# A change to a kernel

A Trainium2 kernel in raw Bass. Each change is traced through the code before it is run; then its result is given, and at the end why.

## The inputs

From the reference program:

~~~python
kernel_name = 'mk_xattn_ffn_d1_seqx_r2_5da952'
~~~

The reference program's inputs, by name, type and shape:

~~~text
x: float32 [16, 512, 512]
ctx_2048: float32 [16, 512, 1024]
mask_BxS2_if0: int32 [16, 512]
L0_xattn_W_in: float32 [512, 512]
L0_xattn_b_in: float32 [512]
L0_xattn_g_res: float32 [512]
L0_xattn_g_init: float32 [1024]
L0_ffn_W_r: float32 [512, 512]
L0_ffn_W_k: float32 [512, 512]
L0_ffn_W_v: float32 [512, 512]
L0_ffn_mu_r: float32 [512]
L0_ffn_mu_k: float32 [512]
~~~

## The kernel

This version passes the check below. Parts that the changes do not touch are left out, as marked.

~~~python
import math
from contextlib import ExitStack
import numpy as np
import concourse.bass as bass
from concourse import mybir
F32 = mybir.dt.float32
F32R = mybir.dt.float32r
BF16 = mybir.dt.bfloat16
I32 = mybir.dt.int32
U32 = mybir.dt.uint32
ALU = mybir.AluOpType
ACT = mybir.ActivationFunctionType
P = 128
LN_EPS = 1e-5
RMS_EPS = 1e-5
EPSILON = 0.001
RING = 3
class Batch:
    def __init__(self, q, off):
        self.q, self.off = q + off // RING if isinstance(q, int) else q, off
        if isinstance(q, int):
            self.off = off % RING
        self.fixed = isinstance(q, int)
        self.slot = off % RING
    def number(self):
        return self.q * RING + self.off
    def plus(self, n):
        return Batch(self.q, self.off + n)
    def round(self):
        return self.q + self.off // RING
    def exists(self, count):
        return not self.fixed or 0 <= self.number() < count
def reached(eng, semaphore, batch, per_batch, done):
    value = batch.number() * per_batch + done
    if isinstance(value, int) and value <= 0:
        return
    eng.wait_ge(semaphore, value)
def hold(eng, passed):
    eng.sem_inc(passed, 1)
def batches(eng, iteration, count):
    rounds = (count - 4) // RING
    for n in range(-1, 1):
        iteration(Batch(0, n))
    with eng.Fori(0, rounds) as q:
        for off in range(1, RING + 1):
            iteration(Batch(q, off))
    for n in range(rounds * RING + 1, count):
        iteration(Batch(0, n))
def decay_powers():
    one = np.float32(1.0)
    dt = np.float32(-math.log(-math.expm1(float(np.float32(-EPSILON)))))
    a = np.float32(math.exp(-float(dt)))
    powers = [one]
    while powers[-1] * a > np.finfo(np.float32).tiny:
        powers.append(powers[-1] * a)
    return [float(p) for p in powers]
def build(nc, x, x_turned, ctx, patch_lens, w_in, b_in, g_res, g_init, w_r, w_k, w_v, mu_r, mu_k, out):
    B, S, D = x.shape
    DG = ctx.shape[2]
    C = D // P
    T = S // P
    H16, W32 = 16, 32
    LAST = B - 1
    SCAN = 3
# ... lines 65 to 67 left out
    with ExitStack() as stack:
        def sb(name, shape, dt=F32):
            return stack.enter_context(nc.sbuf_tensor(name, shape, dt))
        def sem(name):
            return stack.enter_context(nc.semaphore(name))
        def sems(names):
            return [sem(name) for name in names.split()]
        bank = [stack.enter_context(nc.psum_tensor(f"bank{i}", [P, 512], F32)) for i in range(8)]
        mask_rows = nc.dram_tensor("mask_rows", [B, S], F32, kind="Internal").ap()
        s_rows = nc.dram_tensor("s_rows", [S, D], F32, kind="Internal").ap()
# ... lines 78 to 88 left out
        patch_of = sb("patch_of", [P, B, T], U32)
        wt_hi = [sb(f"w{n}_hi", [P, C, D], F32R) for n in "irkv"]
        wt_lo = [sb(f"w{n}_lo", [P, C, D], F32R) for n in "irkv"]
        WIN, WR, WK, WV = range(4)
        ring = [sb(f"ring{i}", [P, T, D]) for i in range(RING)]
        xt = sb("xt", [P, C, S])
        xt_hi, xt_lo = sb("xt_hi", [P, C, S], F32R), sb("xt_lo", [P, C, S], F32R)
        normed = sb("normed", [P, T, D])
        xk_hi, xk_lo = sb("xk_hi", [P, C, S], F32R), sb("xk_lo", [P, C, S], F32R)
        xr_hi, xr_lo = sb("xr_hi", [P, C, S], F32R), sb("xr_lo", [P, C, S], F32R)
        gate = sb("gate", [P, T, D])
        scratch = sb("scratch", [P, 4, S])
        ctx_rows = sb("ctx_rows", [P, DG])
# ... lines 102 to 119 left out
        def f32(ap):
            return ap.bitcast(F32)
        staged = [gate, turned[:, :, 1:S + 1], ring[2], gate]
        lens_loaded, bias_loaded, g_ctx_loaded, mus_loaded, g_loaded = sems("lens_loaded bias_loaded g_ctx_loaded mus_loaded g_loaded")
        w_loaded = [sem(f"w_loaded{i}") for i in range(4)]
        x_loaded = [sem(f"x_loaded{i}") for i in range(RING)]
        xt_loaded, ctx_loaded = sems("xt_loaded ctx_loaded")
        half_ready, ident_ready, average_ready, counts_ready, decay_ready, decay_hi_ready, decay_lo_ready = sems(
            "half_ready ident_ready average_ready counts_ready decay_ready decay_hi_ready decay_lo_ready")
        zero_ready, ones_ready, zeros_ready, s_zeroed, g_ready, mus_ready = sems("zero_ready ones_ready zeros_ready s_zeroed g_ready mus_ready")
        pad_ready, plug_step, index_turned, hots_ready, mask_counted, mask_copied, mask_stored, mask_loaded = sems(
            "pad_ready plug_step index_turned hots_ready mask_counted mask_copied mask_stored mask_loaded")
        plug_turned, patches_ready, table_ready = sems("plug_turned patches_ready table_ready")
        g_applied, w_averaged, w_centred = sems("g_applied w_averaged w_centred")
        w_hi_ready, w_lo_ready = ([sem(f"w{n}_{part}_ready") for n in "irkv"] for part in ("hi", "lo"))
        bn_a_done, mv_a_done, v_a_done, rs_a_done, first_half_read = sems("bn_a_done mv_a_done v_a_done rs_a_done first_half_read")
        xt_hi_ready, xt_lo_ready, proj_done, x2_ready = sems("xt_hi_ready xt_lo_ready proj_done x2_ready")
        bn_c_done, mv_c_done, ms_c_done, v_c_done, rs_c_done = sems("bn_c_done mv_c_done ms_c_done v_c_done rs_c_done")
        u_ready, u_hi_ready, u_lo_ready, s_done, s_copied, s_stored, patch_picked, dep_added = sems(
            "u_ready u_hi_ready u_lo_ready s_done s_copied s_stored patch_picked dep_added")
        far_loaded, far_bn, far_mv, far_ms, far_v, far_rs, far_u, far_u_hi, far_u_lo = sems(
            "far_loaded far_bn far_mv far_ms far_v far_rs far_u far_u_hi far_u_lo")
        far_carried, far_s, far_copied, far_stored, far_over = sems("far_carried far_s far_copied far_stored far_over")
        bn_b_done, mv_b_done, v_b_done, rs_b_done, yn_ready, yn_turned, yt_ready = sems(
            "bn_b_done mv_b_done v_b_done rs_b_done yn_ready yn_turned yt_ready")
        carried, mixed, mix_hi_ready, mix_lo_ready = sems("carried mixed mix_hi_ready mix_lo_ready")
        r_done, gate_ready, k_done, relu_ready, square_ready, ka_hi_ready, ka_lo_ready = sems(
            "r_done gate_ready k_done relu_ready square_ready ka_hi_ready ka_lo_ready")
        v_done, gated, out_ready = sems("v_done gated out_ready")
        stored = [sem(f"stored{t}") for t in range(T)]
        dve_passed, pool_passed = sems("dve_passed pool_passed")
        def tile(t):
            return slice(t * P, (t + 1) * P)
        def is_first(b, n=0):
            return b.fixed and b.number() == n
        def is_last(b):
            return b.fixed and b.number() == LAST
        def ka(b):
            return (xt_hi, xt_lo) if is_last(b) else (xr_hi, xr_lo)
        def scan_bank(b):
            return bank[4 + SCAN if is_first(b, 1) else SCAN]
        def first_bank(b, t):
            return bank[4 + t if is_first(b) else t]
        def mix_row(b, i):
            return (1 - i // C if is_last(b) else i // C), i % C
        x_rows = x.rearrange("b (t p) d -> b p t d", p=P)
        xt_rows = x_turned.rearrange("b (c p) s -> b p c s", p=P)
        out_rows = out.rearrange("b (t p) d -> b p t d", p=P)
        def far_count(eng, b):
            n = b.number()
            return (eng.value_load(far_table[0:1, bass.ds(n, 1)], min_val=0, max_val=1),
                    eng.value_load(far_table[0:1, bass.ds(n + B, 1)], min_val=0, max_val=B - 1))
        SHIFTS = [1 << k for k in range(S.bit_length() - 1)]
        PAD = S // 2
        INDEX_STEP = len(SHIFTS) + 4
        PLUG_STEP = INDEX_STEP + 3 + 2
        block = stack.enter_context(nc.Block())
        @block.sync
        def _(sp):
            def load_w(w, rows):
                sp.dma_start(staged[w][:, :, :], rows.rearrange("(c p) d -> p c d", p=P)).then_inc(w_loaded[w], 16)
            def load_x(b):
                sp.dma_start(ring[b.slot][:, :, :], x_rows[b.number()]).then_inc(x_loaded[b.slot], 16)
            def load_xt(b):
                sp.dma_start(xt[:, :, :], xt_rows[b.number()]).then_inc(xt_loaded, 16)
            def load_ctx(b):
                sp.dma_start(ctx_rows[:, :], ctx[b.number(), 0:P, :]).then_inc(ctx_loaded, 16)
            sp.dma_start(lens[0][:, PAD:PAD + S], patch_lens).then_inc(lens_loaded, 16)
            load_w(WIN, w_in)
            load_xt(Batch(0, 0))
            load_ctx(Batch(0, 0))
            load_x(Batch(0, 0))
            load_w(WR, w_r)
            sp.wait_ge(mask_copied, 1)
            sp.dma_start(mask_rows.rearrange("b (h w) -> h b w", w=W32),
                         mask.rearrange("h (b w) -> h b w", w=W32)).then_inc(mask_stored, 16)
            sp.wait_ge(mask_stored, 16)
            sp.dma_start(mask_b, mask_rows).then_inc(mask_loaded, 16)
            reached(sp, xt_lo_ready, Batch(0, 0), 2, 2)
            load_xt(Batch(0, 1))
            reached(sp, s_stored, Batch(0, 0), 16, 16)
            load_x(Batch(0, 1))
            reached(sp, far_over, Batch(0, 0), 1, 1)
            load_ctx(Batch(0, 1))
            reached(sp, dep_added, Batch(0, 0), T * 16, T * 16)
            load_w(WK, w_k)
            sp.wait_ge(w_lo_ready[WIN], C)
            load_w(WV, w_v)
            def iteration(b):
                new = b.plus(2)
                if new.exists(B) and not is_first(new, 1):
                    reached(sp, dep_added, new.plus(-1), T * 16, T * 16)
                    reached(sp, xt_lo_ready, new.plus(-1), 2, 2)
                    load_xt(new)
                    reached(sp, out_ready, b.plus(-1), T, T)
                    if is_first(new, 2):
                        sp.wait_ge(w_lo_ready[WK], C)
                    load_x(new)
                    reached(sp, far_over, new.plus(-1), 1, 1)
                    load_ctx(new)
                if b.exists(B):
                    for t in range(T):
                        reached(sp, out_ready, b, T, t + 1)
                        sp.dma_start(out_rows[b.number(), :, t, :], gate[:, t, :]).then_inc(stored[t], 16)
            batches(sp, iteration, B)
            for t in range(T):
                sp.wait_ge(stored[t], 16 * B)
        @block.gpsimd
        def _(pool):
            nc.gpsimd.memset(scanned[:, :], 0.0).then_inc(zeros_ready, 1)
            for n in range(2):
                nc.gpsimd.memset(lens[n][:, 0:PAD], 0).then_inc(pad_ready, 1)
            nc.gpsimd.memset(half[:, :], -0.5).then_inc(half_ready, 1)
            nc.gpsimd.memset(average[:, :], 1.0 / D).then_inc(average_ready, 1)
            nc.gpsimd.memset(ident[:, :], 0.0).then_inc(ident_ready, 1)
            pool.wait_ge(ident_ready, 1)
            nc.gpsimd.affine_select(out=ident[:, :], in_=ident[:, :], compare_op=ALU.not_equal, fill=1.0, base=0,
                                    pattern=[[-1, P]], channel_multiplier=1).then_inc(ident_ready, 1)
            nc.gpsimd.iota(count_i[:, :], pattern=[[1, W32]], base=0, channel_multiplier=0).then_inc(counts_ready, 1)
            def make_decay():
                nc.gpsimd.memset(decay[:, :, :], 0.0).then_inc(decay_ready, 1)
                steps = 1
                for k, value in enumerate(powers):
                    for which, base in ((0, 0), (1, P)):
                        pool.wait_ge(decay_ready, max(steps - 1, 1))
                        nc.gpsimd.affine_select(out=decay[:, which, :], in_=decay[:, which, :],
                                                compare_op=ALU.not_equal, fill=value, base=base - k,
                                                pattern=[[1, P]], channel_multiplier=-1).then_inc(decay_ready, 1)
                        steps += 1
            def root_a(b):
                reached(pool, v_a_done, b, 1, 1)
                reached(pool, x2_ready, b.plus(-1), T, T)
                nc.gpsimd.tensor_tensor(rs_a[:, :, 0], v_a[:, b.slot, :], half[:, :], ALU.pow).then_inc(rs_a_done, 1)
            def root_b(b):
                reached(pool, v_b_done, b, 1, 1)
                reached(pool, yn_ready, b.plus(-1), T, T)
                nc.gpsimd.tensor_tensor(rs_b[:, :, 0], v_b[:, :, 0], half[:, :], ALU.pow).then_inc(rs_b_done, 1)
            def root_c(b):
                reached(pool, v_c_done, b, 1, 1)
                reached(pool, u_ready, b.plus(-1), 1, 1)
                nc.gpsimd.tensor_tensor(rs_c[:, :], v_c[:, 1:2], half[:, 0:1], ALU.pow).then_inc(rs_c_done, 1)
            def far(b):
                n = far_count(pool, b)
                with pool.If(n[0] > 0):
                    for c in range(1, T):
                        done = n[1] * (T - 1) + c
                        if c == 1:
                            reached(pool, u_ready, b, 1, 1)
                        else:
                            pool.wait_ge(far_u, done - 1)
                        hold(pool, pool_passed)
                        pool.dma_start(ctx_rows[:, :], ctx[b.number(), c * P:(c + 1) * P, :]).then_inc(far_loaded, 16)
                        pool.wait_ge(far_v, done)
                        nc.gpsimd.tensor_tensor(rs_c[:, :], v_c[:, 1:2], half[:, 0:1], ALU.pow).then_inc(far_rs, 1)
                        pool.wait_ge(far_copied, done)
                        hold(pool, pool_passed)
                        pool.dma_start(s_rows[c * P:(c + 1) * P, :],
                                       far_scanned[:, :]).then_inc(far_stored, 16)
                        pool.wait_ge(far_stored, done * 16)
                        hold(pool, pool_passed)
            def add_patches(b):
# ... lines 281 to 288 left out
                for t in range(T):
                    pool.indirect_dma_start(ring[b.slot][:, t, :], None, s_rows[:, :],
                                            bass.IndirectOffsetOnAxis(ap=patch_now[:, t:t + 1], axis=0),
                                            compute_op=ALU.add).then_inc(dep_added, 16)
            def iteration(b):
                nxt, new = b.plus(1), b.plus(2)
# ... lines 295 to 321 left out
        def _(pe):
            def product(where, lhs_hi, lhs_lo, rhs_hi, rhs_lo, start, stop):
                nc.tensor.matmul(where, lhs_hi, rhs_hi, start=start, stop=False)
                nc.tensor.matmul(where, lhs_hi, rhs_lo, start=False, stop=False)
                return nc.tensor.matmul(where, lhs_lo, rhs_hi, start=False, stop=stop)
            def project_tile(b, t, c):
                last = product(first_bank(b, t)[:, :], xt_hi[:, c, tile(t)], xt_lo[:, c, tile(t)],
                               wt_hi[WIN][:, c, :], wt_lo[WIN][:, c, :], c == 0, c == C - 1)
                if c == C - 1:
                    last.then_inc(proj_done, 1)
                elif is_first(b) and c == C // 2 - 1 and t == T - 1:
                    last.then_inc(first_half_read, 1)
            def project(b):
                for t in range(T):
                    reached(pe, yt_ready, b.plus(-1), T, t + 1)
                    if t == 0:
                        reached(pe, xt_lo_ready, b, 2, 2)
                    for c in range(C):
                        project_tile(b, t, c)
            def scan(b):
                reached(pe, u_lo_ready, b, 1, 1)
                product(scan_bank(b)[:, :], decay_hi[:, 0, :], decay_lo[:, 0, :], u_hi[:, :], u_lo[:, :],
                        True, True).then_inc(s_done, 1)
            def far(b):
                n = far_count(pe, b)
                with pe.If(n[0] > 0):
                    for c in range(1, T):
                        done = n[1] * (T - 1) + c
                        if c > 1:
                            pe.wait_ge(far_copied, done - 1)
                        else:
                            reached(pe, s_copied, b, 1, 1)
                        product(scan_bank(b)[:, :], decay_hi[:, 1, :], decay_lo[:, 1, :], u_hi[:, :], u_lo[:, :],
                                True, False).then_inc(far_carried, 1)
                        pe.wait_ge(far_u_lo, done)
                        product(scan_bank(b)[:, :], decay_hi[:, 0, :], decay_lo[:, 0, :], u_hi[:, :], u_lo[:, :],
                                False, True).then_inc(far_s, 1)
            def gate_product(b):
                order = [(t, c) for t in range(T) for c in range(C)]
                if is_first(b):
                    order = [(t, c) for c in range(C) for t in range(T)]
                for t, c in order:
                    if c == 0:
                        reached(pe, gated, b.plus(-1), T, t + 1)
                    if t == 0:
                        reached(pe, mix_lo_ready, b, 2 * C, c + 1 + (C if is_last(b) else 0))
                        if is_first(b):
                            pe.wait_ge(w_lo_ready[WR], C)
                    last = product(bank[4 + t][:, :], xr_hi[:, c, tile(t)], xr_lo[:, c, tile(t)],
                                   wt_hi[WR][:, c, :], wt_lo[WR][:, c, :], c == 0, c == C - 1)
                    if c == C - 1:
                        last.then_inc(r_done, 1)
            def key_product(b):
                for m in range(C):
                    if is_first(b):
                        pe.wait_ge(w_lo_ready[WK], C)
                    if is_last(b):
                        reached(pe, yt_ready, b, T, T)
                    else:
                        reached(pe, x2_ready, b.plus(1), T, m + 1)
                    for c in range(C):
                        if m == 0:
                            reached(pe, mix_lo_ready, b, 2 * C, c + 1 + (0 if is_last(b) else C))
                        last = product(bank[m][:, :], wt_hi[WK][:, c, tile(m)], wt_lo[WK][:, c, tile(m)],
                                       xk_hi[:, c, :], xk_lo[:, c, :], c == 0, c == C - 1)
                    last.then_inc(k_done, 1)
            def value_product(b, t, first, last):
                ka_hi, ka_lo = ka(b)
                if first == 0:
                    reached(pe, gate_ready, b, T, t + 1)
                    if is_first(b) and t == 0:
                        pe.wait_ge(w_lo_ready[WV], C)
                for m in range(first, last):
                    if t == 0:
                        reached(pe, ka_lo_ready, b, C, m + 1)
                    done = product(bank[4 + t][:, :], ka_hi[:, m, tile(t)], ka_lo[:, m, tile(t)],
                                   wt_hi[WV][:, m, :], wt_lo[WV][:, m, :], m == 0, m == C - 1)
                if last == C:
                    done.then_inc(v_done, 1)
            def turn(b):
                for t in range(T):
                    reached(pe, yn_ready, b, T, t + 1)
                    if b.plus(-1).exists(B):
                        reached(pe, relu_ready, b.plus(-1), C, t + 1)
                    if t == SCAN and b.plus(1).exists(B):
                        reached(pe, s_copied, b.plus(1), 1, 1)
                        reached(pe, far_over, b.plus(1), 1, 1)
                    for c in range(C):
                        last = nc.tensor.transpose(first_bank(b, t)[:, tile(c)], normed[:, t, c * P:(c + 1) * P],
                                                   ident[:, :])
                    last.then_inc(yn_turned, 1)
            def iteration(b):
                nxt, new = b.plus(1), b.plus(2)
                if is_first(nxt):
                    first_steps(new)
                    return
                if nxt.exists(B) and not is_first(nxt, 1):
                    project(nxt)
                if b.exists(B) and not is_last(b):
                    gate_product(b)
                    key_product(b)
                    if is_last(nxt):
                        turn(nxt)
                    value_product(b, 0, 0, C - 1)
                    value_product(b, 1, 0, C - 1)
                    value_product(b, 0, C - 1, C)
                    value_product(b, 1, C - 1, C)
                if is_last(b):
                    key_product(b)
                    gate_product(b)
                    for t in range(T):
                        value_product(b, t, 0, C)
                if new.exists(B):
                    scan(new)
                    far(new)
                if b.exists(B) and not is_last(b):
                    for t in range(2, T):
                        value_product(b, t, 0, C)
                if nxt.exists(B) and not is_last(nxt):
                    turn(nxt)
            def first_steps(b):
                reached(pe, far_over, b.plus(-1), 1, 1)
                for c in range(C):
                    reached(pe, xt_lo_ready, b, 2, c // 2 + 1)
                    for t in range(T - 1):
                        project_tile(b, t, c)
                reached(pe, x2_ready, b.plus(-1), T, T)
                scan(b)
                far(b)
                turn(b.plus(-1))
                for c in range(C):
                    project_tile(b, T - 1, c)
            def average_chunk(c):
                pe.wait_ge(g_applied, c + 1)
                return nc.tensor.matmul(bank[2][:, :], average[:, :], staged[WIN][:, c, :], start=c == 0, stop=c == C - 1)
            pe.wait_ge(average_ready, 1)
            for c in range(C // 2):
                average_chunk(c)
            pe.wait_ge(ident_ready, 2)
            pe.wait_ge(plug_step, INDEX_STEP)
            for j in range(T):
                last = nc.tensor.transpose(bank[1][:, j * B:(j + 1) * B], index_f[:, tile(j)], ident[0:B, 0:B])
            last.then_inc(index_turned, 1)
            for c in range(C // 2, C):
# ... lines 466 to 468 left out
            for n in range(B):
                for j in range(T):
                    last = nc.tensor.matmul(bank[0][0:H16, n * W32:(n + 1) * W32], high_hot[:, j * B + n, :],
                                            low_hot[:, j * B + n, :], start=j == 0, stop=j == T - 1)
            last.then_inc(mask_counted, 1)
            pe.wait_ge(decay_lo_ready, 1)
            scan(Batch(0, 0))
            for c in range(C):
                reached(pe, xt_lo_ready, Batch(0, 0), 2, c // 2 + 1)
                pe.wait_ge(w_lo_ready[WIN], c + 1)
                for t in range(T):
                    project_tile(Batch(0, 0), t, c)
                    if c == 0 and t == 1:
                        pe.wait_ge(plug_step, PLUG_STEP)
                        for j in range(T):
                            nc.tensor.transpose(bank[0][:, j * B:(j + 1) * B], plug_b[:, tile(j)], ident[0:B, 0:B])
                        nc.tensor.matmul(bank[1][0:1, 0:B], plug_b[:, S - 1:S], ident[0:B, 0:B], start=True,
                                         stop=True).then_inc(plug_turned, 1)
                if c == 2:
# ... lines 488 to 491 left out
        def _(act):
            def copy(to, of):
                return nc.scalar.activation(to, of, ACT.Copy)
            def weight_hi(w):
                for c in range(C):
                    if w == WIN:
                        act.wait_ge(w_centred, c + 1)
                    else:
                        act.wait_ge(w_loaded[w], 16)
                    copy(wt_hi[w][:, c, :], staged[w][:, c, :]).then_inc(w_hi_ready[w], 1)
            def x_hi(b, n):
                reached(act, xt_loaded, b, 16, 16)
                if is_first(b, 1) and n == 0:
                    act.wait_ge(first_half_read, 1)
                else:
                    reached(act, proj_done, b.plus(-1), T, T)
                copy(xt_hi[:, 2 * n:2 * n + 2, :], xt[:, 2 * n:2 * n + 2, :]).then_inc(xt_hi_ready, 1)
            def u_high(b):
                reached(act, u_ready, b, 1, 1)
                reached(act, far_over, b.plus(-1), 1, 1)
                reached(act, s_done, b.plus(-1), 1, 1)
                copy(u_hi[:, :], u[:, :]).then_inc(u_hi_ready, 1)
            def store_scan(b):
                reached(act, s_copied, b, 1, 1)
                reached(act, dep_added, b.plus(-1), T * 16, T * 16)
                act.dma_start(s_rows[0:P, :], scanned[:, :]).then_inc(s_stored, 16)
            def carry(b, i):
                which, c = mix_row(b, i)
                if i >= 2:
                    reached(act, mixed, b, 2 * C, i - 1)
                nc.scalar.activation(scratch[:, i % 2, :], turned[:, c, 0:S], ACT.Copy,
                                     scale=mus[:, 2 + which, c:c + 1]).then_inc(carried, 1)
# ... lines 524 to 540 left out
            def gates(b):
                for t in range(T):
                    reached(act, r_done, b, T, t + 1)
                    reached(act, stored[t], b, 16, 0)
                    if is_first(b):
                        act.wait_ge(w_lo_ready[WV], C)
                    nc.scalar.activation(gate[:, t, :], bank[4 + t][:, :], ACT.Sigmoid).then_inc(gate_ready, 1)
            def squares(b):
                for m in range(C):
                    reached(act, k_done, b, C, m + 1)
                    if m == 0:
                        reached(act, mix_lo_ready, b, 2 * C, 2 * C)
                    if m >= 2:
                        reached(act, ka_lo_ready, b, C, m - 1)
                    nc.scalar.activation(scratch[:, m % 2, :], bank[m][:, :], ACT.Relu).then_inc(relu_ready, 1)
                    reached(act, relu_ready, b, C, m + 1)
                    nc.scalar.activation(scratch[:, 2 + m % 2, :], scratch[:, m % 2, :], ACT.Square).then_inc(square_ready, 1)
                    reached(act, square_ready, b, C, m + 1)
                    copy(ka(b)[0][:, m, :], scratch[:, 2 + m % 2, :]).then_inc(ka_hi_ready, 1)
            def turned_out(b):
                for t in range(T):
                    reached(act, yn_turned, b, T, t + 1)
                    if t == 0:
                        reached(act, mix_lo_ready, b.plus(-1), 2 * C, 2 * C)
                        if is_first(b):
                            act.wait_ge(w_lo_ready[WR], C)
                    copy(turned[:, :, 1 + t * P:1 + (t + 1) * P],
                         first_bank(b, t)[:, :].rearrange("p (c n) -> p c n", c=C)).then_inc(yt_ready, 1)
# ... lines 569 to 611 left out
            for n in range(1, T):
                act.dma_start(s_rows[tile(n), :], scanned[:, :]).then_inc(s_zeroed, 16)
            act.wait_ge(g_loaded, 16)
            act.wait_ge(w_loaded[WIN], 16)
# ... lines 616 to 631 left out
        def _(dve):
            steps = [0]
            def step(instruction):
                instruction.then_inc(plug_step, 1)
                steps[0] += 1
                dve.wait_ge(plug_step, steps[0])
            def low(to, whole, high):
                return nc.vector.tensor_tensor(to, whole, high, ALU.subtract)
            def u_low(b):
                reached(dve, u_hi_ready, b, 1, 1)
                low(u_lo[:, :], u[:, :], f32(u_hi[:, :])).then_inc(u_lo_ready, 1)
            def scan_out(b):
                reached(dve, s_done, b, 1, 1)
                reached(dve, s_stored, b, 16, 0)
                nc.vector.tensor_tensor(scanned[:, :], scan_bank(b)[:, :], bias[:, :], ALU.add).then_inc(s_copied, 1)
            def x_lo(b, n):
                reached(dve, xt_hi_ready, b, 2, n + 1)
                low(xt_lo[:, 2 * n:2 * n + 2, :], xt[:, 2 * n:2 * n + 2, :],
                    f32(xt_hi[:, 2 * n:2 * n + 2, :])).then_inc(xt_lo_ready, 1)
            def weight_lo(w, first=0, last=C):
                for c in range(first, last):
                    dve.wait_ge(w_hi_ready[w], c + 1)
                    low(wt_lo[w][:, c, :], staged[w][:, c, :], f32(wt_hi[w][:, c, :])).then_inc(w_lo_ready[w], 1)
            def add_out(b, t):
                reached(dve, gated, b, T, t + 1)
                nc.vector.tensor_tensor(gate[:, t, :], gate[:, t, :], ring[b.slot][:, t, :], ALU.add).then_inc(out_ready, 1)
            def statistics_a(b, t):
                dve.wait_ge(x_loaded[b.slot], (b.round() + 1) * 16)
                nc.vector.bn_stats(bn_a[:, t, :], ring[b.slot][:, t, :]).then_inc(bn_a_done, 1)
            def stats_a(b, first=0):
                for t in range(first, T):
                    statistics_a(b, t)
                reached(dve, bn_a_done, b, T, T)
                hold(dve, dve_passed)
                for t in range(T):
                    nc.vector.bn_aggr(mv_a[:, t, :], bn_a[:, t, :]).then_inc(mv_a_done, 1)
                reached(dve, mv_a_done, b, T, T)
                nc.vector.tensor_scalar(v_a[:, b.slot, :], mv_a[:, :, 1], 1.0 + RMS_EPS, RMS_EPS * LN_EPS,
                                        ALU.mult, ALU.add).then_inc(v_a_done, 1)
            def stats_c(b):
                reached(dve, ctx_loaded, b, 16, 16)
                for h in range(2):
                    nc.vector.bn_stats(bn_c[:, 6 * h:6 * h + 6], ctx_rows[:, h * D:(h + 1) * D]).then_inc(bn_c_done, 1)
                reached(dve, bn_c_done, b, 2, 2)
                hold(dve, dve_passed)
                nc.vector.bn_aggr(mv_c[:, :], bn_c[:, :]).then_inc(mv_c_done, 1)
                reached(dve, mv_c_done, b, 1, 1)
                nc.vector.scalar_tensor_tensor(v_c[:, 0:1], mv_c[:, 0:1], mv_c[:, 0:1], mv_c[:, 1:2],
                                               ALU.mult, ALU.add).then_inc(ms_c_done, 1)
                reached(dve, ms_c_done, b, 1, 1)
                nc.vector.tensor_scalar(v_c[:, 1:2], v_c[:, 0:1], RMS_EPS, None, ALU.add).then_inc(v_c_done, 1)
            def scan_input(b):
                reached(dve, rs_c_done, b, 1, 1)
                reached(dve, u_lo_ready, b.plus(-1), 1, 1)
                nc.vector.scalar_tensor_tensor(u[:, :], ctx_rows[:, 0:D], rs_c[:, :], g_ctx[:, :],
                                               ALU.mult, ALU.mult).then_inc(u_ready, 1)
            def far(b):
                n = far_count(dve, b)
                with dve.If(n[0] > 0):
                    for c in range(1, T):
                        done = n[1] * (T - 1) + c
                        dve.wait_ge(far_loaded, done * 16)
                        for h in range(2):
                            nc.vector.bn_stats(bn_c[:, 6 * h:6 * h + 6], ctx_rows[:, h * D:(h + 1) * D]).then_inc(far_bn, 1)
                        dve.wait_ge(far_bn, done * 2)
                        hold(dve, dve_passed)
                        nc.vector.bn_aggr(mv_c[:, :], bn_c[:, :]).then_inc(far_mv, 1)
                        dve.wait_ge(far_mv, done)
                        nc.vector.scalar_tensor_tensor(v_c[:, 0:1], mv_c[:, 0:1], mv_c[:, 0:1], mv_c[:, 1:2],
                                                       ALU.mult, ALU.add).then_inc(far_ms, 1)
                        dve.wait_ge(far_ms, done)
                        nc.vector.tensor_scalar(v_c[:, 1:2], v_c[:, 0:1], RMS_EPS, None, ALU.add).then_inc(far_v, 1)
                        dve.wait_ge(far_rs, done)
                        nc.vector.scalar_tensor_tensor(u[:, :], ctx_rows[:, 0:D], rs_c[:, :], g_ctx[:, :],
                                                       ALU.mult, ALU.mult).then_inc(far_u, 1)
                        dve.wait_ge(far_u, done)
                        dve.wait_ge(far_carried, done)
                        nc.vector.tensor_copy(u_hi[:, :], u[:, :]).then_inc(far_u_hi, 1)
                        dve.wait_ge(far_u_hi, done)
                        low(u_lo[:, :], u[:, :], f32(u_hi[:, :])).then_inc(far_u_lo, 1)
                        dve.wait_ge(far_s, done)
                        if c > 1:
                            dve.wait_ge(far_stored, (done - 1) * 16)
                        nc.vector.tensor_tensor(far_scanned[:, :], scan_bank(b)[:, :], bias[:, :],
                                                ALU.add).then_inc(far_copied, 1)
                    dve.wait_ge(far_copied, n[1] * (T - 1) + T - 1)
                    hold(dve, dve_passed)
            def mix(b, i):
                which, c = mix_row(b, i)
                reached(dve, carried, b, 2 * C, i + 1)
                nc.vector.scalar_tensor_tensor(scratch[:, 2 + i % 2, :], turned[:, c, 1:S + 1],
                                               mus[:, which, c:c + 1], scratch[:, i % 2, :],
                                               ALU.mult, ALU.add).then_inc(mixed, 1)
            def mix_low(b, i):
                which, c = mix_row(b, i)
                reached(dve, mix_hi_ready, b, 2 * C, i + 1)
                hi, lo = ((xr_hi, xr_lo), (xk_hi, xk_lo))[which]
                low(lo[:, c, :], scratch[:, 2 + i % 2, :], f32(hi[:, c, :])).then_inc(mix_lo_ready, 1)
            def mixing(b, first, last):
                for i in range(first, last):
                    if i == 0:
                        reached(dve, yt_ready, b, T, T)
                        reached(dve, ka_lo_ready, b.plus(-1), C, C)
                    if i >= 2:
                        reached(dve, mix_lo_ready, b, 2 * C, i - 1)
                    mix(b, i)
                    if i >= 1:
                        mix_low(b, i - 1)
                if last == 2 * C:
                    mix_low(b, last - 1)
            def add_x(b, t):
                reached(dve, proj_done, b, T, t + 1)
                if t == 0:
                    reached(dve, dep_added, b, T * 16, T * 16)
                    reached(dve, rs_a_done, b, 1, 1)
                nc.vector.scalar_tensor_tensor(ring[b.slot][:, t, :], first_bank(b, t)[:, :], rs_a[:, t, :],
                                               ring[b.slot][:, t, :], ALU.mult, ALU.add).then_inc(x2_ready, 1)
            def stats_b(b):
                for t in range(T):
                    reached(dve, x2_ready, b, T, t + 1)
                    nc.vector.bn_stats(bn_b[:, t, :], ring[b.slot][:, t, :]).then_inc(bn_b_done, 1)
                reached(dve, bn_b_done, b, T, T)
                hold(dve, dve_passed)
                for t in range(T):
                    nc.vector.bn_aggr(mv_b[:, t, :], bn_b[:, t, :]).then_inc(mv_b_done, 1)
                reached(dve, mv_b_done, b, T, T)
                nc.vector.tensor_scalar(v_b[:, :, 0], mv_b[:, :, 1], LN_EPS, None, ALU.add).then_inc(v_b_done, 1)
            def norm_b(b):
                reached(dve, rs_b_done, b, 1, 1)
                reached(dve, yn_turned, b.plus(-1), T, T)
                for t in range(T):
                    nc.vector.tensor_scalar(normed[:, t, :], ring[b.slot][:, t, :], mv_b[:, t, 0:1], rs_b[:, t, :],
                                            ALU.subtract, ALU.mult).then_inc(yn_ready, 1)
            def gating(b, t):
                reached(dve, v_done, b, T, t + 1)
                reached(dve, gate_ready, b, T, t + 1)
                nc.vector.tensor_tensor(gate[:, t, :], bank[4 + t][:, :], gate[:, t, :], ALU.mult).then_inc(gated, 1)
            def ka_low(b, m):
                ka_hi, ka_lo = ka(b)
                reached(dve, ka_hi_ready, b, C, m + 1)
                low(ka_lo[:, m, :], scratch[:, 2 + m % 2, :], f32(ka_hi[:, m, :])).then_inc(ka_lo_ready, 1)
            def iteration(b):
                nxt, new = b.plus(1), b.plus(2)
                if is_first(nxt):
                    for t in range(T):
                        add_x(nxt, t)
                        if t == 0:
                            scan_input(new)
                        if t == 2:
                            u_low(new)
                    stats_b(nxt)
                    scan_out(new)
                    far(new)
                    dve.sem_inc(far_over, 1)
                    norm_b(nxt)
                    stats_a(new, 2)
                    return
                if b.exists(B):
                    mixing(b, C if is_last(b) else 0, 2 * C if is_last(b) else C + 1)
                if is_first(b):
                    weight_lo(WK)
                    weight_lo(WV)
                if nxt.exists(B):
                    add_x(nxt, 0)
                    add_x(nxt, 1)
                if b.exists(B) and not is_last(b):
                    mixing(b, C + 1, 2 * C - 1)
                if nxt.exists(B):
                    add_x(nxt, 2)
                if b.exists(B) and not is_last(b):
                    mixing(b, 2 * C - 1, 2 * C)
                if nxt.exists(B):
                    add_x(nxt, 3)
                    stats_b(nxt)
                if is_first(b):
# ... lines 807 to 821 left out
                    dve.sem_inc(far_over, 1)
                    add_out(b, 0)
                    add_out(b, 1)
                    gating(b, 2)
                    gating(b, 3)
                    add_out(b, 2)
                    add_out(b, 3)
                    return
                if new.exists(B):
                    stats_a(new)
                    stats_c(new)
                if nxt.exists(B):
                    norm_b(nxt)
                for m in range(C):
                    if b.exists(B):
                        ka_low(b, m)
                    if new.exists(B):
                        if m in (1, 2):
                            x_lo(new, m - 1)
                        if m == 2:
                            scan_input(new)
                if is_last(nxt):
                    mixing(nxt, 0, C)
                if new.exists(B):
                    u_low(new)
                if b.exists(B):
                    gating(b, 0)
                    gating(b, 1)
                if new.exists(B):
                    scan_out(new)
                    far(new)
                    dve.sem_inc(far_over, 1)
                if b.exists(B):
                    add_out(b, 0)
                    add_out(b, 1)
                    gating(b, 2)
                    gating(b, 3)
                    add_out(b, 2)
                    add_out(b, 3)
            dve.wait_ge(lens_loaded, 16)
            dve.wait_ge(pad_ready, 2)
            here, there = lens
            for shift in SHIFTS:
                step(nc.vector.tensor_tensor(there[:, PAD:PAD + S], here[:, PAD:PAD + S],
                                             here[:, PAD - shift:PAD + S - shift], ALU.add))
                here, there = there, here
            step(nc.vector.tensor_scalar(index_f, here[:, PAD:PAD + S], -1.0, None, ALU.add))
            step(nc.vector.tensor_scalar(index_s, index_f, 0.0, float(S), ALU.is_lt, ALU.mult))
            step(nc.vector.tensor_tensor(index_s, index_f, index_s, ALU.add))
            step(nc.vector.tensor_scalar(index_f, index_s, -1.0, float(2 * S - 1), ALU.max, ALU.min))
            assert steps[0] == INDEX_STEP
            dve.wait_ge(counts_ready, 1)
            dve.wait_ge(index_turned, 1)
            step(nc.vector.tensor_copy(index_i[:, 0, :], bank[1][:, 0:T * B]))
            step(nc.vector.tensor_scalar(index_i[:, 1, :], index_i[:, 0, :], 5, None, ALU.arith_shift_right))
            step(nc.vector.tensor_scalar(index_i[:, 2, :], index_i[:, 0, :], W32 - 1, None, ALU.bitwise_and))
            nc.vector.tensor_tensor(high_hot, index_i[:, 1, :].unsqueeze(2).to_broadcast([P, T * B, H16]),
                                    count_i[:, 0:H16].unsqueeze(1).to_broadcast([P, T * B, H16]),
                                    ALU.is_equal).then_inc(hots_ready, 1)
            nc.vector.tensor_tensor(low_hot, index_i[:, 2, :].unsqueeze(2).to_broadcast([P, T * B, W32]),
                                    count_i[:, :].unsqueeze(1).to_broadcast([P, T * B, W32]),
                                    ALU.is_equal).then_inc(hots_ready, 1)
            stats_c(Batch(0, 0))
            dve.wait_ge(mask_counted, 1)
            nc.vector.tensor_scalar(mask, bank[0][0:H16, :], 1.0, None, ALU.min).then_inc(mask_copied, 1)
            dve.wait_ge(g_ready, 1)
            scan_input(Batch(0, 0))
# ... lines 889 to 891 left out
            for c in range(C):
                nc.vector.tensor_tensor(staged[WIN][:, c, :], staged[WIN][:, c, :], bank[2][:, :],
                                        ALU.subtract).then_inc(w_centred, 1)
                if c == 0:
                    u_low(Batch(0, 0))
                if c == 0:
                    x_lo(Batch(0, 0), 0)
                else:
                    weight_lo(WIN, c - 1, c)
                if c == 1:
# ... lines 902 to 908 left out
            dve.wait_ge(ones_ready, 1)
            step(nc.vector.tensor_tensor_scan(sums_b, ones_b, mask_b, 0.0, ALU.mult, ALU.add))
            step(nc.vector.tensor_scalar(plug_b, sums_b, -1.0, 0.0, ALU.add, ALU.max))
            assert steps[0] == PLUG_STEP
            statistics_a(Batch(0, 0), 0)
            dve.wait_ge(plug_turned, 1)
            nc.vector.tensor_copy(patch_of[:, :, :],
                                  bank[0][:, 0:T * B].rearrange("p (t b) -> p b t", b=B)).then_inc(patches_ready, 1)
            step(nc.vector.tensor_scalar(far_f[:, 0, :], bank[1][0:1, 0:B], float(P), None, ALU.is_ge))
            step(nc.vector.tensor_tensor_scan(far_f[:, 1, :], ones_b[0:1, 0:B], far_f[:, 0, :], 0.0, ALU.mult, ALU.add))
            step(nc.vector.tensor_tensor(far_f[:, 2, :], far_f[:, 1, :], far_f[:, 0, :], ALU.subtract))
            nc.vector.tensor_copy(far_table[:, 0:B], far_f[:, 0, :]).then_inc(table_ready, 1)
# ... lines 921 to 925 left out
            dve.wait_ge(mus_loaded, 32)
            nc.vector.tensor_scalar(mus[:, 2:4, :], mus[:, 0:2, :], -1.0, 1.0, ALU.mult, ALU.add).then_inc(mus_ready, 1)
            dve.wait_ge(mus_ready, 1)
            dve.wait_ge(zero_ready, 1)
# ... lines 930 to 936 left out
_INS = ["x", "ctx_2048", "mask_BxS2_if0", "L0_xattn_W_in", "L0_xattn_b_in", "L0_xattn_g_res", "L0_xattn_g_init",
        "L0_ffn_W_r", "L0_ffn_W_k", "L0_ffn_W_v", "L0_ffn_mu_r", "L0_ffn_mu_k"]
_TURNED = {"L0_xattn_W_in", "L0_ffn_W_r", "L0_ffn_W_k", "L0_ffn_W_v"}
def layouts(inputs):
    arrays = {}
    for name in _INS:
        a = np.asarray(inputs[name])
        arrays[f"in_{name}"] = np.ascontiguousarray(a.T if name in _TURNED else a)
        if name == "x":
            arrays["in_x_turned"] = np.ascontiguousarray(a.transpose(0, 2, 1))
    return arrays
def kernel(**inputs):
    import concourse.bacc as bacc
    from concourse.bass_utils import run_bass_kernel_spmd
    nc = bacc.Bacc("TRN2", target_bir_lowering=False, num_devices=1)
    arrays = layouts(inputs)
    args = [nc.dram_tensor(name, a.shape, mybir.dt.from_np(a.dtype), kind="ExternalInput").ap()
            for name, a in arrays.items()]
    args.append(nc.dram_tensor("out_0", arrays["in_x"].shape, F32, kind="ExternalOutput").ap())
    build(nc, *args)
    r = run_bass_kernel_spmd(nc, [arrays], core_ids=[0])
    return r.results[0]["out_0"]
~~~

## The check

Each version is built for the chip and then run in the instruction-level simulator with its race detector on. The run must end, and the outputs must be finite and agree with the reference within bounds. A version can fail by a data race, a semaphore race, a deadlock, NaN or inf, wrong values, a read of memory that it has not written, or a refusal by the build. The simulator fills memory that was never written with NaN and refuses most reads of bytes that still belong to an earlier tile. The race detector takes semaphore waits and drains, with what follows from them, as order. Queue order serves between TensorE's matmuls and transposes, except in the row-tile case below; on another engine it does not order a compute instruction's write after an earlier compute instruction's read, whatever the distance. It also counts as data races, when nothing orders them, two engines on one PSUM bank and 32-partition quadrant, reads included; two matmuls from different row tiles of one tiling mode into one bank and quadrant; and two Pool instructions in which different Q7 cores both read or both write the same 16 partitions, the cores being counted from each operand's start partition. A wait on an engine's compute instruction covers its earlier compute instructions. Most reads of SBUF or PSUM bytes last written under another tensor's name are refused, padding included.

## Change 1, to the kernel above

~~~diff
--- before.py
+++ after.py
@@ -147,6 +147,8 @@
             "r_done gate_ready k_done relu_ready square_ready ka_hi_ready ka_lo_ready")
         v_done, gated, out_ready = sems("v_done gated out_ready")
         stored = [sem(f"stored{t}") for t in range(T)]
+        half_v_done, half_gated, half_out = sems("half_v_done half_gated half_out")
+        half_stored = [sem(f"half_stored{h}") for h in range(2)]
         dve_passed, pool_passed = sems("dve_passed pool_passed")
         def tile(t):
             return slice(t * P, (t + 1) * P)
@@ -160,6 +162,10 @@
             return bank[4 + SCAN if is_first(b, 1) else SCAN]
         def first_bank(b, t):
             return bank[4 + t if is_first(b) else t]
+        def half_tile(h):
+            return slice(h * D // 2, (h + 1) * D // 2)
+        def half_bank(h, t):
+            return bank[(1 - h) * 4 + t]
         def mix_row(b, i):
             return (1 - i // C if is_last(b) else i // C), i % C
         x_rows = x.rearrange("b (t p) d -> b p t d", p=P)
@@ -218,12 +224,19 @@
                     reached(sp, far_over, new.plus(-1), 1, 1)
                     load_ctx(new)
                 if b.exists(B):
-                    for t in range(T):
+                    for t in range(T - 1 if is_last(b) else T):
                         reached(sp, out_ready, b, T, t + 1)
                         sp.dma_start(out_rows[b.number(), :, t, :], gate[:, t, :]).then_inc(stored[t], 16)
+                if is_last(b):
+                    for h in range(2):
+                        sp.wait_ge(half_out, h + 1)
+                        sp.dma_start(out_rows[LAST, :, T - 1, half_tile(h)],
+                                     gate[:, T - 1, half_tile(h)]).then_inc(half_stored[h], 16)
             batches(sp, iteration, B)
             for t in range(T):
-                sp.wait_ge(stored[t], 16 * B)
+                sp.wait_ge(stored[t], 16 * (B - 1 if t == T - 1 else B))
+            for h in range(2):
+                sp.wait_ge(half_stored[h], 16)
         @block.gpsimd
         def _(pool):
             nc.gpsimd.memset(scanned[:, :], 0.0).then_inc(zeros_ready, 1)
@@ -398,6 +411,14 @@
                                    wt_hi[WV][:, m, :], wt_lo[WV][:, m, :], m == 0, m == C - 1)
                 if last == C:
                     done.then_inc(v_done, 1)
+            def value_halves(b, t):
+                ka_hi, ka_lo = ka(b)
+                reached(pe, gate_ready, b, T, t + 1)
+                for h in range(2):
+                    for m in range(C):
+                        done = product(half_bank(h, t)[:, half_tile(h)], ka_hi[:, m, tile(t)], ka_lo[:, m, tile(t)],
+                                       wt_hi[WV][:, m, half_tile(h)], wt_lo[WV][:, m, half_tile(h)], m == 0, m == C - 1)
+                    done.then_inc(half_v_done, 1)
             def turn(b):
                 for t in range(T):
                     reached(pe, yn_ready, b, T, t + 1)
@@ -429,8 +450,9 @@
                 if is_last(b):
                     key_product(b)
                     gate_product(b)
-                    for t in range(T):
+                    for t in range(T - 1):
                         value_product(b, t, 0, C)
+                    value_halves(b, T - 1)
                 if new.exists(B):
                     scan(new)
                     far(new)
@@ -766,6 +788,15 @@
                 reached(dve, v_done, b, T, t + 1)
                 reached(dve, gate_ready, b, T, t + 1)
                 nc.vector.tensor_tensor(gate[:, t, :], bank[4 + t][:, :], gate[:, t, :], ALU.mult).then_inc(gated, 1)
+            def half_outs(b, t):
+                reached(dve, gate_ready, b, T, t + 1)
+                for h in range(2):
+                    dve.wait_ge(half_v_done, h + 1)
+                    nc.vector.tensor_tensor(gate[:, t, half_tile(h)], half_bank(h, t)[:, half_tile(h)], gate[:, t, half_tile(h)],
+                                            ALU.mult).then_inc(half_gated, 1)
+                    dve.wait_ge(half_gated, h + 1)
+                    nc.vector.tensor_tensor(gate[:, t, half_tile(h)], gate[:, t, half_tile(h)], ring[b.slot][:, t, half_tile(h)],
+                                            ALU.add).then_inc(half_out, 1)
             def ka_low(b, m):
                 ka_hi, ka_lo = ka(b)
                 reached(dve, ka_hi_ready, b, C, m + 1)
@@ -855,6 +886,10 @@
                     add_out(b, 0)
                     add_out(b, 1)
                     gating(b, 2)
+                if is_last(b):
+                    add_out(b, 2)
+                    half_outs(b, 3)
+                elif b.exists(B):
                     gating(b, 3)
                     add_out(b, 2)
                     add_out(b, 3)
~~~

### Trace

**Step 1. The diff, hunk by hunk.**
- Semaphores: `half_v_done`, `half_gated`, `half_out`, and `half_stored[0..1]`, five new ones.
- Helpers: `half_tile(h)` is a column slice of D. `half_bank(h, t)` is `bank[(1 - h) * 4 + t]`.
- SP: for the last batch, the `stored` loop stops at t = 2, and two half DMAs of `gate[:, 3, ...]` follow. The final waits change for `stored[3]` and gain `half_stored`.
- PE: new `value_halves`. In the last batch it replaces `value_product(b, 3, 0, C)`.
- DVE: new `half_outs`. The tail of `iteration` is split into `is_last(b)` and `elif b.exists(B)`.
- - Touched memory: banks 7 and 3, `gate[:, 3, :]`, `ring[slot][:, 3, :]`, `wt_*[WV]`, `ka_hi` and `ka_lo`, and out rows of the last batch.

**Step 2. Shapes.** A product writes `[:, :]` of a 512-column bank from rhs `wt_hi[WV][:, m, :]` of width D, so D = 512 and C = 4. `first_bank(b, t)[:, tile(c)]` with `c * P` agrees. `key_product` writes `bank[m][:, :]` from rhs `xk_hi[:, c, :]` of width S, which gives S = 512 and T = 4. `slice(h * D // 2, (h + 1) * D // 2)` evaluates left to right: h = 0 gives 0:256, h = 1 gives 256:512. The halves are disjoint and cover the row. `half_bank(0, 3)` is bank[7], `half_bank(1, 3)` is bank[3]. Both exist. Each matmul has K = 128, M = 128, N = 256, and output bytes 0–1023 or 1024–2047 of one 2 KiB bank, which is legal.

**Step 3. Which batches take the new path?** `is_last(b)` requires `b.fixed`. The Fori part passes a register q, so it is false there. The tail `range(rounds * RING + 1, count)` ends at B − 1, with integer q, so LAST is passed once as b on each engine. With b = −1, `is_first(nxt)` returns early on PE and DVE, and on SP `is_last` is false. The new counters therefore start at 0 and are used once, so bare values h + 1 are correct.

**Step 4. Is bank 7 free for half 0?** In the last batch PE runs `key_product`, `gate_product`, `value_product` for t = 0, 1, 2, then `value_halves(b, 3)`. Bank 7 holds the r product of t = 3. Its reader is ACT: `nc.scalar.activation(gate[:, t, :], bank[4 + t][:, :], ACT.Sigmoid).then_inc(gate_ready, 1)`. PE waits `reached(pe, gate_ready, b, T, t + 1)`, that is 4·LAST + 4, the full count. The read is complete. DVE's older read of bank 7 belongs to gating of batch LAST − 1, and `gate_product` waited for `gated` before writing. Bank 7 is closed by the gate_ready wait.

**Step 5. Is bank 3 free for half 1?** This is a new user of the bank at this point. Its occupants in order are: the scan, the projection of LAST, the turn of LAST, and key product m = 3. The last reader is ACT's Relu with m = 3, `scratch[:, m % 2, :], bank[m][:, :]`, and `value_halves` has no `relu_ready` wait. Does another wait imply it? `value_product(b, 0, 0, C)` waits `ka_lo_ready` up to 4·LAST + 4 at m = 3. DVE's `ka_low(b, 3)` increments it after `ka_hi_ready` 4·LAST + 4. ACT issues that `ka_hi` copy after waiting on `square_ready`, and the Square after waiting on `relu_ready` of m = 3. The chain Relu → Square → copy → low → PE is all on completion semaphores, so the bank's last reader is finished.
Older readers: ACT's `turned_out` of t = 3 is covered by `reached(pe, yt_ready, b, T, T)` in `key_product`. DVE's `add_x` and `scan_out` reads precede the turn's writes through `yn_ready` and `s_copied`.

**Step 6. Accumulation bits.** In each half, m = 0 gives `start` on the hi·hi product and the other eleven accumulate. The Trainium skill on PSUM says such a first matmul clears the has_written bits over the whole bank on the quadrants written. The two groups sit in different banks and run one after the other, so neither disturbs the other. Stale columns (256:512 of bank 7, 0:256 of bank 3) are not read, since DVE uses `half_bank(h, t)[:, half_tile(h)]` as well.

**Step 7. Do PE and DVE overlap in a bank?** After half 0, `half_v_done` is 1 and DVE reads bank 7 while PE writes bank 3. Different banks. DVE reads bank 3 only at `half_v_done` ≥ 2, put on the last matmul of half 1, and TensorE completes in order. Meanwhile DVE may still be in `gating(b, 2)` on bank 6 when PE writes bank 7; that is also apart.

**Step 8. DVE sequence on gate.** `half_outs` waits gate_ready 4·LAST + 4, so the sigmoid is in. For h = 0: multiply into gate 0:256 incrementing `half_gated`, wait 1, add ring, `half_out` 1. For h = 1: multiply on 256:512, wait 2, add, `half_out` 2. Every same-engine read after write has its wait. The multiply takes one PSUM and one SBUF input. The add takes two SBUF inputs both starting at partition 0. Ring t = 3 was written by `add_x`, and `stats_b` waited x2_ready on it. No load follows into this slot at the end.

**Step 9. SP.** For LAST it waits out_ready 4·LAST + 1, 2, 3. DVE gives these from `add_out` 0, 1, 2, each needing `gated` 4·LAST + 1..3, provided by gating 0, 1, 2. Half DMA 0 reads gate 0:256 after `half_out` ≥ 1 while DVE writes 256:512. The bytes are disjoint. DRAM columns are disjoint as well.

**Step 10. Lost increments.** `v_done`, `gated` and `out_ready` end one short at 4·B − 1, and `stored[3]` ends at 16·(B − 1). Printed waiters for a full batch use `b.plus(-1)` and so need at most LAST − 1. The ending wait on `stored[3]` was lowered to `16 * (B - 1 if t == T - 1 else B)`. ACT's `reached(act, stored[t], b, 16, 0)` for LAST needs 16·(B − 1), which is met. Each `half_stored` gets exactly 16 and is waited for. ACT and Pool iteration lines are left out, so a wait there on the last batch's counts cannot be seen.

**Step 11. DVE branch structure.** For a middle b: add_out 0, 1, gating 2, then elif: gating 3, add_out 2, 3. Same as the old order. For b = 0 the separate block returns earlier with its own gating. A nonexistent b takes neither branch.

**Step 12. Deadlock and semaphore budget.** Printed semaphores total 112, now 117, against the 256 on the core, of which some are reserved. No SBUF is added.

**Step 13. Weighing.** No fault emerged. The riskiest new access is the half-1 write to bank 3 without its own Relu wait. `reached(pe, ka_lo_ready, b, C, m + 1)` at m = 3 of t = 0 closes it through the ACT and DVE chain. The forecast is that the version passes; the residual risk is a left-out line waiting on a lowered count.

Verdict before the run: it passes the check (chance of passing: 94 in 100).

### Result

The version passed the check. It also gave the right result on a Trainium2 chip.

## Why change 1 passed

A near version failed with a data race:

~~~text
PsumBankConflict: PSUM bank conflict (core 0): DVE READ(bank7) and the earlier PE WRITE(bank7) both use PSUM bank 7, partitions 0-31, and nothing orders them: the earlier instruction is PE instruction #3465 and engine DVE is only synchronized with PE instructions through #3453.
Prior Instruction I-3632 :  PE Matmult out=[dt.float32@bank7_set+256:[[512, 128], [1, 256]]] in=[dt.float32r@wv_hi_set+1792:[[2048, 128], [1, 256]], dt.float32r@xt_lo_set+1920:[[2048, 128], [1, 128]]] start_tensor_calc=False stop_tensor_calc=True tile_size=(128, 128) tile_position=(0, 0)  update:S[half_v_done]++1
[cut]
~~~

From that version to this one:

~~~diff
--- before.py
+++ after.py
@@ -165,4 +165,6 @@
         def half_tile(h):
             return slice(h * D // 2, (h + 1) * D // 2)
+        def half_bank(h, t):
+            return bank[(1 - h) * 4 + t]
         def mix_row(b, i):
             return (1 - i // C if is_last(b) else i // C), i % C
@@ -415,5 +417,5 @@
                 for h in range(2):
                     for m in range(C):
-                        done = product(bank[4 + t][:, half_tile(h)], ka_hi[:, m, tile(t)], ka_lo[:, m, tile(t)],
+                        done = product(half_bank(h, t)[:, half_tile(h)], ka_hi[:, m, tile(t)], ka_lo[:, m, tile(t)],
                                        wt_hi[WV][:, m, half_tile(h)], wt_lo[WV][:, m, half_tile(h)], m == 0, m == C - 1)
                     done.then_inc(half_v_done, 1)
@@ -791,5 +793,5 @@
                 for h in range(2):
                     dve.wait_ge(half_v_done, h + 1)
-                    nc.vector.tensor_tensor(gate[:, t, half_tile(h)], bank[4 + t][:, half_tile(h)], gate[:, t, half_tile(h)],
+                    nc.vector.tensor_tensor(gate[:, t, half_tile(h)], half_bank(h, t)[:, half_tile(h)], gate[:, t, half_tile(h)],
                                             ALU.mult).then_inc(half_gated, 1)
                     dve.wait_ge(half_gated, h + 1)
~~~

The weak point is DVE reading half 0 while PE computes half 1. The deciding line is `return bank[(1 - h) * 4 + t]`: at t = 3, half 0 uses bank 7 and half 1 uses bank 3. DVE reads bank 3 only after `half_v_done` reaches 2, which rests on half 1's last matmul.

The near version used `bank[4 + t]` for both halves. Its prior instruction, I-3632, writes `bank7_set+256` and increments `half_v_done`, so it ends half 1. DVE was synchronized only through PE #3453, and the conflict is with #3465, a gap of 12, exactly one half's matmuls (4 values of m, 3 products each). DVE had therefore waited for half 0 only. Disjoint columns do not help: by the message, and by the Trainium skill's page on PSUM, the conflict goes by bank and 32-partition quadrant. The near version on a chip was not run.

The new bank 3 write is also safe. Its last reader, the Relu of m = 3, precedes Square, the hi copy and `ka_low(b, 3)`, and PE waits for that low part at `reached(pe, ka_lo_ready, b, C, m + 1)` in tile 0. Bank 7's sigmoid read is closed by `reached(pe, gate_ready, b, T, t + 1)`.

The trace in hindsight. The forecast was right. Step 7 decided it: while DVE reads bank 7, PE writes bank 3. Step 5 closed the new use of bank 3, with two slips.

Step 5, "Its occupants in order are: the scan, the projection of LAST, the turn of LAST": the key product of LAST − 1 at m = 3 lies between projection and turn; the turn's `relu_ready` wait covers its reader. The list also omits the turn of LAST − 1 at t = 3, between the scan and the projection; its reader is covered by `reached(pe, yt_ready, b.plus(-1), T, t + 1)` in `project`.

Step 5, "precede the turn's writes through yn_ready and s_copied": the turn of LAST skips `s_copied`, since `b.plus(1).exists(B)` is false. That wait stands in the turn of LAST − 1, ahead of the projection.

Step 10 left the unprinted ACT and Pool waits open; the finished run settles that none of them hangs on the lowered counts.

To carry over. When one PSUM result is split so that a second engine drains the first part while TensorE computes the next, check that the parts lie in different banks (or quadrants), not just different columns, and trace the last reader of any bank newly borrowed.
